# A change to a kernel

A Trainium2 kernel in raw Bass. Each change is traced through the code before it is run; then its result is given, and at the end why.

## The inputs

From the reference program:

~~~python
kernel_name = 'mk_conv_preact_d4_conv_nchw32_r4_824ed0'
~~~

The reference program's inputs, by name, type and shape:

~~~text
x: float32 [16, 32, 64, 64]
L0_conv_weights_r: float32 [4, 32, 32, 8, 16]
L0_conv_weights_i: float32 [4, 32, 32, 8, 16]
L1_conv_gain: float32 [1, 6]
L2_conv_weight: float32 [32, 32, 5, 5]
L3_conv_weights: float32 [32, 32, 64, 64]
~~~

## The kernel

This version passes the check below. Parts that the changes do not touch are left out, as marked.

~~~python
from contextlib import ExitStack
import numpy as np
import concourse.bass as bass
from concourse import mybir
F32 = mybir.dt.float32
F16 = mybir.dt.float16
I32 = mybir.dt.int32
ALU = mybir.AluOpType
ACT = mybir.ActivationFunctionType
AX = mybir.AxisListType
B, C, N = 16, 32, 64
P = 128
Q = B * C // P
IB = P // C
PIX = N * N
CH = 512
NCH = PIX // CH
ROWS = CH // N
SLOT = N // 2
# ... lines 20 to 25 left out
KX = sum(len(b) for b in L0_BLOCKS)
SLOT_AT = [[8 * (f // 2) + 2 * k + f % 2 for k in range(4)] for f in range(SLOT // 4)]
PS = 8
# ... lines 29 to 34 left out
START = 32
def constants():
# ... lines 37 to 45 left out
    fw = np.stack([np.cos(ang * np.outer(n, kt)), -np.sin(ang * np.outer(n, kt))], 1)
# ... lines 47 to 55 left out
    fw = np.stack([np.cos(ang * np.outer(n, s)), -np.sin(ang * np.outer(n, s))], 1)
# ... lines 57 to 63 left out
    out["l3_iw"] = two(iw[sum(SLOT_AT, [])].reshape(2 * SLOT, N))
    f0 = np.zeros((N, 2, N, 2))
    i0 = np.zeros((N, 2, N, 2))
    for half in range(2):
        for m in range(SLOT):
            at = half * SLOT + m
            if m:
                f0[:, half, at, 0], f0[:, half, at, 1] = np.cos(ang * n * m), -np.sin(ang * n * m)
                i0[at, 0, :, half], i0[at, 1, :, half] = 2 * np.cos(ang * n * m) / N, -2 * np.sin(ang * n * m) / N
            else:
                f0[:, half, at, 0], f0[:, half, at, 1] = 1.0, (-1.0) ** n
                i0[at, 0, :, half], i0[at, 1, :, half] = 1.0 / N, (-1.0) ** n / N
    out["l3_fh0"] = f0.transpose(0, 1, 3, 2).reshape(P, P)
    out["l3_ih0"] = i0.reshape(P, P)
# ... lines 78 to 86 left out
    r = np.sqrt(ky ** 2 + kx8 ** 2).astype(np.float32)
    r = np.clip(r / np.float32(np.sqrt(2.0 * (PS // 2) ** 2) + 1e-08), 0, 1).astype(f)
    centers = np.linspace(0.0, 1.0, NB)
    w = np.maximum(1.0 - np.abs(r[None] - centers[:, None]) / (1.0 / (NB - 1)), 0)
    w = w / (w.sum(0, keepdims=True) + 1e-08)
    out["l1_band"] = np.concatenate([w, w], 1)
    out["l1_high"] = np.concatenate([(r >= 0.6), (r >= 0.6)]).astype(f)[:, None]
    wide = np.zeros((P, 12 + 124 + IB + 124))
    for b in range(IB):
        wide[b * C:(b + 1) * C, 12 + 124 + b] = 1.0 / C
    out["l1_mean"] = wide
# ... lines 98 to 109 stand in the diff
    m = np.stack([np.stack([c, s], -1), np.stack([-s, c], -1)], 1)
    return m.reshape(2 * len(a), 2 * len(b))
class Program:
    def __init__(self, nc, ctx, ins, out):
        self.nc, self.ins, self.out, self.names = nc, ins, out, set()
        self.ctx = ctx
        self.X = self.sb(ctx, "X", [P, Q, PIX])
        self.ident = self.sb(ctx, "ident", [P, P])
        self.pair = self.sb(ctx, "pair", [P, P])
        self.bn = self.sb(ctx, "bn", [P, NCH, 6])
        self.mv = self.sb(ctx, "mv", [P, 2])
        self.st = self.sb(ctx, "st", [P, Q, 2])
        self.gm = self.sb(ctx, "gm", [P, Q, 2])
        self.var = self.sb(ctx, "var", [P, Q])
        self.sd = self.sb(ctx, "sd", [P, Q])
        self.rstd = self.sb(ctx, "rstd", [P, Q])
        self.shift = self.sb(ctx, "shift", [P, Q])
        self.eps = self.sb(ctx, "eps", [P, 2])
        self.banks = ctx.enter_context(nc.psum_tensor("bank", [P, 8, CH], F32))
        self.psum = [self.banks[:, i] for i in range(8)]
# ... lines 130 to 136 stand in the diff
    def sem(self, name):
        assert name not in self.names
        self.names.add(name)
        return self.ctx.enter_context(self.nc.semaphore(name))
    def keep_warm(self, pe, n):
        for _ in range(n):
            pe.transpose(self.psum[7][:, 0:P], self.ident[:], self.ident[:])
    def chunk_stats(self, dve, q, c, step):
        dve.sem_inc(self.pace, 1)
        dve.bn_stats(self.bn[:, c, :], self.X[:, q, c * CH:(c + 1) * CH]).then_inc(step, 1)
    def group_stats(self, dve, q, step):
        at = (NCH + 2) * q
        dve.wait_ge(step, at + NCH)
        dve.sem_inc(self.pace, 1)
        dve.bn_aggr(self.mv[:], self.bn[:].rearrange("p a b -> p (a b)")).then_inc(step, 1)
        dve.wait_ge(step, at + NCH + 1)
        dve.tensor_copy(self.st[:, q, 0:1], self.mv[:, 0:1])
        dve.scalar_tensor_tensor(self.st[:, q, 1:2], self.mv[:, 0:1], self.mv[:, 0:1], self.mv[:, 1:2],
                                 ALU.mult, ALU.add).then_inc(step, 1)
        dve.wait_ge(step, at + NCH + 2)
    def stats_stage(self, name, loads=(), copies=()):
        summed, read, deviation, done = (self.sem(f"{name}_{x}") for x in ("sum", "var", "dev", "norm"))
        gm, sm = self.gm, self.psum[0]
        const = self.sem(f"{name}_const")
        with self.nc.Block() as block:
            @block.sync
            def _(sp):
                for t, n in loads:
                    sp.dma_start(t[:], self.ins[n]).then_inc(const, 16)
                for to, of in copies:
                    sp.dma_start(to, of).then_inc(const, 16)
                if loads or copies:
                    sp.wait_ge(const, 16 * (len(loads) + len(copies)))
            @block.tensor
            def _(pe):
                pe.matmul(sm[:, 0:2 * Q], self.pair[:], self.st[:].rearrange("p q t -> p (q t)"),
# ... lines 173 to 187 left out
                dve.wait_ge(deviation, 1)
                dve.reciprocal(self.rstd[:], self.sd[:]).then_inc(done, 1)
                dve.wait_ge(done, 1)
                dve.scalar_tensor_tensor(self.shift[:], gm[:, :, 0], -1.0, self.rstd[:], ALU.mult, ALU.mult)
    def normalise(self, act, dst, q, c, ready, patches=False):
        to, of = dst[:, c * CH:(c + 1) * CH], self.X[:, q, c * CH:(c + 1) * CH]
        if patches:
            to = to.rearrange("p (a y x) -> p a y x", a=PS, x=PS)
            of = of.rearrange("p (y a x) -> p a y x", y=PS, x=PS)
        act.activation(to, of, ACT.Identity,
                       scale=self.rstd[:, bass.ds(q, 1)], bias=self.shift[:, bass.ds(q, 1)]).then_inc(ready, 1)
# ... lines 199 to 346 stand in the diff
        self.norm_by_act, self.norm_by_dve = norm_by_act, norm_by_dve
        self.by = [1 if j % 2 and rows_by_act else 0 for j in range(NCH)]
        self.fw, self.fh, self.fh0 = mats
        self.turned, self.turned_read, self.high, self.made, self.kept = (
            pr.sem(f"{name}_{n}") for n in ("turned", "turned_read", "high", "made", "kept"))
        self.ready = [pr.sem(f"{name}_ready{c}") for c in range(NCH)]
        self.rows_read = [pr.sem(f"{name}_rows_read{e}") for e in range(2)]
        self.S = len(slot_at)
        self.G = NCH + self.S
        self.RW = 2 * 2 * 4 * self.S
        self.src = pr.sb(ctx, f"{name}_src", [P, PIX])
        self.th, self.tl = ([pr.sb(ctx, f"{name}_{n}{p}", [P, CH], F16) for p in range(4)] for n in ("th", "tl"))
        self.rows = pr.sb(ctx, f"{name}_rows", [P, N, 2, 4 * self.S])
        self.ch, self.cl = (pr.sb(ctx, f"{name}_{n}", [P, IB, 4 * self.S, C], F16) for n in ("ch", "cl"))
    def wait_rows(self, pe, q, j):
        for e in range(2):
            n = self.by[:j + 1].count(e)
            if n:
                pe.wait_ge(self.rows_read[e], self.by.count(e) * q + n)
    def products(self, pe):
        ps, S, G, RW = self.pr.psum, self.S, self.G, self.RW
        AHEAD = 3
        def product(to, h, l, m):
            pe.matmul(to, h, m[:, 0], start=True, stop=False)
            pe.matmul(to, h, m[:, 1], start=False, stop=False)
            return pe.matmul(to, l, m[:, 0], start=False, stop=True)
        pe.sem_inc(self.turned, START)
        self.pr.keep_warm(pe, 7)
        with pe.Fori(0, Q) as q:
            def turn(j):
                pe.wait_ge(self.ready[j], q + 1)
                if j >= 4:
                    pe.wait_ge(self.turned_read, G * q + j - 3)
                for k in range(4):
                    at = (4 * j + k) * P
                    m = pe.transpose(ps[j % 4][:, k * P:(k + 1) * P], self.src[:, at:at + P], self.pr.ident[:])
                m.then_inc(self.turned, 1)
            for j in range(AHEAD):
                turn(j)
            for j in range(NCH):
                if j + AHEAD < NCH:
                    turn(j + AHEAD)
                pe.wait_ge(self.turned_read, G * q + j + 1)
# ... lines 390 to 397 left out
                m.then_inc(self.made, 1)
            self.wait_rows(pe, q, NCH - 1)
            def turn_columns(s):
                if s >= 4:
                    pe.wait_ge(self.turned_read, G * q + NCH + s - 3)
                for k in range(4):
                    m = pe.transpose(ps[s % 4][:, k * P:(k + 1) * P],
                                     self.rows[:, :, :, self.slot_at[s][k]].rearrange("p h r -> p (h r)"),
                                     self.pr.ident[:])
                m.then_inc(self.turned, 1)
            for s in range(AHEAD):
                turn_columns(s)
            for s in range(S):
                if s + AHEAD < S:
                    turn_columns(s + AHEAD)
                pe.wait_ge(self.turned_read, G * q + NCH + s + 1)
# ... lines 414 to 425 left out
                m.then_inc(self.made, 1)
    def copy_rows(self, eng, copy, q, j):
        eng.wait_ge(self.made, self.G * q + j + 1)
        copy(self.rows[:, ROWS * j:ROWS * j + ROWS].rearrange("p h r k -> p (h r k)"),
             self.pr.psum[4 + j % 4][:, 0:4 * self.RW]).then_inc(self.rows_read[self.by[j]], 1)
    def high_parts(self, act, keep):
        pr, ps, S, G = self.pr, self.pr.psum, self.S, self.G
        act.sem_inc(self.kept, START)
        def group(q, more):
# ... lines 435 to 438 left out
            for j in range(NCH):
                act.wait_ge(self.turned, START + G * q + j + 1)
                if j >= 4:
                    act.wait_ge(self.made, G * q + j - 3)
                act.copy(self.th[j % 4][:], ps[j % 4][:]).then_inc(self.high, 1)
# ... lines 444 to 449 left out
            def keep_filling(s):
                act.wait_ge(self.made, G * q + NCH + s + 1)
                keep(q, s).then_inc(self.kept, 1)
            for s in range(S):
                act.wait_ge(self.turned, START + G * q + NCH + s + 1)
# ... lines 455 to 466 left out
    def low_parts(self, dve):
        pr, ps, S, G = self.pr, self.pr.psum, self.S, self.G
# ... lines 469 to 472 left out
        def group(q, more):
# ... lines 474 to 476 left out
            for j in range(NCH):
                dve.wait_ge(self.high, G * q + j + 1)
                dve.tensor_tensor(self.tl[j % 4][:], ps[j % 4][:], self.th[j % 4][:], ALU.subtract
                                  ).then_inc(self.turned_read, 1)
                normalise_next(j)
                if j and not self.by[j - 1]:
                    self.copy_rows(dve, dve.tensor_copy, q, j - 1)
            if not self.by[NCH - 1]:
                self.copy_rows(dve, dve.tensor_copy, q, NCH - 1)
            for s in range(S):
                dve.wait_ge(self.high, G * q + NCH + s + 1)
                at = slice(4 * s, 4 * s + 4)
                dve.tensor_tensor(self.cl[:, :, at].rearrange("p b s c -> p s b c"),
                                  ps[s % 4][:].rearrange("p (s b c) -> p s b c", s=4, b=IB),
                                  self.ch[:, :, at].rearrange("p b s c -> p s b c"), ALU.subtract
                                  ).then_inc(self.turned_read, 1)
# ... lines 493 to 495 left out
        with dve.Fori(0, Q - 1) as q:
            group(q, True)
        group(Q - 1, False)
def l0_forward_stage(pr, filt, mats, xb, wb, w_loaded, xb_loaded):
    nc, ps = pr.nc, pr.psum
    negated, moved = pr.sem("f0_negated"), pr.sem("f0_moved")
    S = KT // 4
    with ExitStack() as ctx:
        fwd = Forward(pr, ctx, "f0", mats, [[S * k + s for k in range(4)] for s in range(S)],
                      False, {1: 0, 3: 1, 5: 2, 7: 3, 9: 4, 11: 5}, {8: 6, 10: 7})
        xm = pr.sb(ctx, "f0_xm", [P, 2, S, KX, 2, IB])
        with nc.Block() as block:
# ... lines 508 to 513 stand in the diff
                        sp.dma_start(wb[to:to + C, w // 2].rearrange("p o x y -> p (o x y)"),
                                     pr.ins[n][w].rearrange("i o x y -> i (o x y)")).then_inc(w_loaded, 16)
                with sp.Fori(0, Q - 1) as q:
                    sp.wait_ge(negated, S * q + S)
                    for part in range(2):
                        sp.dma_start(pr.xf[q, part].rearrange("c (s k) n -> s c (k n)", s=4),
                                     xm[:, part].rearrange("p s k r b -> p (s k r b)")).then_inc(moved, 16)
                    sp.wait_ge(moved, START + 32 * q + 32)
                    for w in range(4):
                        for part in range(2):
                            to = (w % 2 * 2 + part) * C
                            n = len(L0_BLOCKS[w])
                            sp.dma_start(xb[to:to + C, w // 2, q, :, 0:n].rearrange("c k x r b -> c k (x r b)"),
                                         pr.xf[q, part, :, :, L0_OFF[w] * 2 * IB:(L0_OFF[w] + n) * 2 * IB]
# ... lines 528 to 532 left out
            def last_group(eng, copy, blocks):
                eng.wait_ge(negated, S * Q)
                for w in blocks:
                    n = len(L0_BLOCKS[w])
                    for part in range(2):
                        to = (w % 2 * 2 + part) * C
                        for k in range(4):
                            copy(xb[to:to + C, w // 2, Q - 1, S * k:S * k + S, 0:n].rearrange(
                                "c s x r b -> c s (x r b)"),
                                xm[k * C:(k + 1) * C, part, :, L0_OFF[w]:L0_OFF[w] + n].rearrange(
                                    "c s x r b -> c s (x r b)"))
            @block.scalar
            def _(act):
                def keep(q, s):
                    if s == 0:
                        act.wait_ge(moved, START + 32 * q)
                    made = ps[4 + s % 4][:, 0:IB * 2 * KX].rearrange("p (b k r) -> p k r b", b=IB, r=2)
# ... lines 550 to 565 left out
def l0_mix_stage(pr, filt, xb, wb, w_loaded, xb_loaded, y):
    nc, ps = pr.nc, pr.psum
    mixed = pr.sem("m0_mixed")
    used = [len(b) for b in L0_BLOCKS]
    PAIR = 4 * K2
    seq = pr.sem("m0_seq")
    with ExitStack() as ctx:
        scaled = pr.sb(ctx, "c2_scaled", [P, C, KS * KS])
        parts = [pr.sb(ctx, f"c2_part{i}", [P, C, KS * KS], F16) for i in range(2)]
        with nc.Block() as block:
            @block.tensor
            def _(pe):
                pe.wait_ge(w_loaded, 16 * 8)
                pe.wait_ge(xb_loaded, 16 * 8 * (Q - 1))
                for t in range(KT // 4):
                    for n in range(PAIR):
                        for w in range(4):
# ... lines 583 to 586 left out
                            at = slice(w % 2 * 2 * C, (w % 2 + 1) * 2 * C)
                            last = pe.matmul(ps[m // 16][w * C:(w + 1) * C, m % 16 * 2 * B:(m % 16 + 1) * 2 * B],
                                             wb[at, w // 2, :, x, kt],
                                             xb[at, w // 2, :, kt, x].rearrange("p q r b -> p r q b"),
                                             start=True, stop=True)
                    last.then_inc(mixed, 1)
            def copy_out(copy, t, bank):
                for kt in (2 * bank, 2 * bank + 1):
                    for w in range(4):
                        copy(y[kt % 4 * C:(kt % 4 + 1) * C, t, L0_OFF[w]:L0_OFF[w] + used[w]].rearrange(
                            "p x r b -> p (x r b)"),
                            ps[bank][w * C:(w + 1) * C, kt % 2 * CH // 2:kt % 2 * CH // 2 + used[w] * 2 * B])
# ... lines 599 to 617 stand in the diff
    K = P // 2 if 2 * modes <= P // 2 else P
    SG = slots // 4
    HG = N // rows4 // 4
    AHEAD = 3
    per = CH // (rows4 * N)
    staged, turned, turned_read = (pr.sem(f"{name}_{n}") for n in ("staged", "turned", "turned_read"))
    made, made_read, turned2, turned2_read = (pr.sem(f"{name}_{n}") for n in
                                              ("made", "made_read", "turned2", "turned2_read"))
    pixels, added, step, stored = (pr.sem(f"{name}_{n}") for n in ("pixels", "added", "step", "stored"))
    padded = pr.sem(f"{name}_padded")
    out_groups = pr.out.rearrange("(q b) c h w -> q (b c) (h w)", b=IB)
    with ExitStack() as ctx:
        yq = pr.sb(ctx, f"{name}_yq", [P, SG, modes, 2, IB])
        cols = pr.sb(ctx, f"{name}_cols", [P, slots, IB, C])
        rows = pr.sb(ctx, f"{name}_rows", [P, N, slots, 2])
        tt = [pr.sb(ctx, f"{name}_tt{p}", [P, CH]) for p in range(4)]
        mh, mh0, mw = mats
        with nc.Block() as block:
            @block.sync
            def _(sp):
                if last:
                    with sp.Fori(0, Q) as q:
                        for part in range(4):
                            sp.wait_ge(added, START + NCH * q + NCH // 4 * (part + 1))
                            at = slice(part * PIX // 4, (part + 1) * PIX // 4)
                            sp.dma_start(out_groups[q][:, at], pr.X[:, q, at]).then_inc(stored, 16)
                    sp.wait_ge(stored, 16 * 4 * Q)
# ... lines 645 to 649 left out
            def _(pool):
                if K < P:
                    pool.memset(cols[K:P], 0.0).then_inc(padded, 1)
                else:
                    pool.sem_inc(padded, 1)
                with pool.Fori(1, Q) as q:
                    pool.wait_ge(turned, START + SG * q)
# ... lines 657 to 659 left out
            def _(pe):
                pe.sem_inc(turned, START)
                with pe.Fori(0, Q) as q:
                    def turn(s):
                        pe.wait_ge(staged, SG * q + s + 1)
                        if s >= 4:
                            pe.wait_ge(turned_read, SG * q + s - 3)
                        pe.sem_inc(pr.pace, 1)
                        for b in range(IB):
                            m = pe.transpose(ps[s % 4][0:K, b * P:(b + 1) * P],
                                             yq[:, s].rearrange("p k r b -> p (k r) b")[:, :, b], pr.ident[:])
                        m.then_inc(turned, 1)
# ... lines 672 to 674 left out
                    for s in range(SG):
                        if s + AHEAD < SG:
                            turn(s + AHEAD)
                        pe.wait_ge(turned_read, SG * q + s + 1)
                        if s < 4:
                            pe.wait_ge(added, START + NCH * q + s - 3)
                        else:
                            pe.wait_ge(made_read, SG * q + s - 3)
# ... lines 683 to 686 left out
                        m.then_inc(made, 1)
                    pe.wait_ge(made_read, SG * q + SG)
# ... lines 689 to 713 left out
            def _(dve):
                dve.sem_inc(added, START)
# ... lines 716 to 730 left out
            def _(act):
                with act.Fori(0, Q) as q:
                    def copy_columns(s):
                        act.wait_ge(turned, START + SG * q + s + 1)
                        act.copy(cols[0:K, 4 * s:4 * s + 4].rearrange("p s b o -> p b s o"),
                                 ps[s % 4][0:K, :].rearrange("p (b s o) -> p b s o", b=IB, s=4)
                                 ).then_inc(turned_read, 1)
                    for s in range(AHEAD):
                        copy_columns(s)
                    for s in range(SG):
                        if s + AHEAD < SG:
                            copy_columns(s + AHEAD)
                        act.wait_ge(made, SG * q + s + 1)
                        act.copy(rows[:, :, 4 * s:4 * s + 4, :].rearrange("p h s r -> p s h r"),
                                 ps[4 + s % 4][:].rearrange("p (s h r) -> p s h r", s=4, r=2)).then_inc(made_read, 1)
                    for g in range(HG):
# ... lines 747 to 749 left out
                        act.copy(tt[g % 4][:], ps[g % 4][:]).then_inc(turned2_read, 1)
def l1_edge_stage(pr, means, tables, edge, mm):
    nc, ps = pr.nc, pr.psum
    ready, window, meant = (pr.sem(f"e1_{n}") for n in ("ready", "window", "meant"))
    seq, root, picked, spread = (pr.sem(f"e1_{n}") for n in ("seq", "root", "picked", "spread"))
    zeroed, high = pr.sem("e1_zeroed"), pr.sem("e1_high")
    split = [pr.sem(f"e1_split{p}") for p in range(2)]
    HC = NCH // 2
    gained, mask, mats = (pr.sem(f"e1_{n}") for n in ("gained", "mask", "mats"))
    HALO = ROWS + 2
    with ExitStack() as ctx:
        src = pr.sb(ctx, "e1_src", [P, PIX])
# ... lines 762 to 775 left out
        with nc.Block() as block:
            @block.sync
            def _(sp):
                sp.dma_start(gain[:], pr.ins["L1_conv_gain"].rearrange("a n -> n a")).then_inc(gained, 16)
# ... lines 780 to 788 left out
            def _(pe):
# ... lines 790 to 794 left out
                with pe.Fori(0, Q // 2) as i:
                    for p in range(2):
                        q = 2 * i + p
                        pe.wait_ge(window, q + 1)
                        for s in range(NCH):
                            w = wq[p][:, 124 - B * s:124 - B * s + P]
                            pe.wait_ge(split[s % 2], START + HC * q + s // 2 + 1)
                            for part in (hi, lo16):
                                rows = part[:, q, :].rearrange("p (h w) -> p h w", w=N)
                                last = pe.matmul(ps[0][:], w, part[:, q, s * CH:(s + 1) * CH], start=False, stop=False,
                                                 skip_group_check=True)
                                if s > 0:
# ... lines 807 to 809 left out
                                    last = pe.matmul(ps[1][:, N:2 * N], above, rows[:, ROWS * s, :], start=False,
                                                     stop=False, skip_group_check=True)
                        last.then_inc(meant, 1)
                pe.wait_ge(gained, 16)
                pe.matmul(ps[4][:, 0:1], band[:], gain[:], start=True, stop=True).then_inc(mask, 1)
                pe.wait_ge(mats, 4)
# ... lines 816 to 818 left out
                for s in range(PS):
                    last = pe.matmul(ps[2][0:B, s * PS:(s + 1) * PS], pick[:, B * s:B * s + B], es[:],
                                     start=True, stop=True)
                last.then_inc(picked, 1)
                pe.wait_ge(seq, 18)
                for q in range(Q):
                    last = pe.matmul(ps[3][:, q * N:(q + 1) * N], spread_m[:, q * P:(q + 1) * P], eb[:],
                                     start=True, stop=True)
                last.then_inc(spread, 1)
            def low_part(eng, q, j):
                at = slice(j * CH, (j + 1) * CH)
                eng.wait_ge(high, NCH * q + j + 1)
                eng.tensor_tensor(lo16[:, q, at], src[:, at], hi[:, q, at], ALU.subtract).then_inc(split[j % 2], 1)
            @block.gpsimd
            def _(pool):
                pool.sem_inc(split[1], START)
# ... lines 835 to 898 left out
def l1_filter_stage(pr, mm, edge):
    nc, ps = pr.nc, pr.psum
    ready, turned = pr.sem("p1_ready"), pr.sem("p1_turned")
    turned_read, filtered, added, scaled = (pr.sem(f"p1_{n}") for n in ("turned_read", "filtered", "added", "scaled"))
    finished, step = pr.sem("p1_finished"), pr.sem("p1_step")
    with ExitStack() as ctx:
        src = pr.sb(ctx, "p1_src", [P, PIX])
        tt = [pr.sb(ctx, f"p1_tt{p}", [P, CH]) for p in range(2)]
        tmp = [pr.sb(ctx, f"p1_tmp{p}", [P, PS, PS * PS]) for p in range(2)]
        with nc.Block() as block:
            @block.tensor
            def _(pe):
                pe.sem_inc(turned, START)
                pr.keep_warm(pe, 6)
                with pe.Fori(0, Q) as q:
                    def turn(j):
                        pe.wait_ge(ready, NCH * q + j + 1)
                        if j >= 2:
                            pe.wait_ge(turned_read, NCH * q + j - 1)
                        for k in range(4):
                            m = pe.transpose(ps[j % 2][:, k * P:(k + 1) * P],
                                             src[:, (4 * j + k) * P:(4 * j + k + 1) * P], pr.ident[:])
                        m.then_inc(turned, 1)
# ... lines 922 to 980 left out
class Filter5:
    def __init__(self, pr, ctx):
        self.pr = pr
# ... lines 984 to 990 left out
        self.loaded, self.found, self.spread = (pr.sem(f"c2_{n}") for n in (
            "w_loaded", "w_found", "w_spread"))
    def load(self, sp):
        w = self.pr.ins["L2_conv_weight"].rearrange("o c y x -> c o (y x)")
        for i in range(4):
            sp.dma_start(self.raw[i * C:(i + 1) * C], w).then_inc(self.loaded, 16)
# ... lines 997 to 1039 left out
        for to, of in zip((self.high, self.low), parts):
# ... lines 1041 to 1045 left out
def l2_stage(pr, filt):
    nc, ps = pr.nc, pr.psum
    ready, padded, high, low = ([pr.sem(f"c2_{n}{b}") for b in range(IB)] for n in ("ready", "padded", "high", "low"))
    conv, added, step, scales = (pr.sem(f"c2_{n}") for n in ("conv", "added", "step", "scales"))
# ... lines 1050 to 1052 left out
    with ExitStack() as ctx:
        R = pr.sb(ctx, "c2_r", [P, IB, HP, HP])
        rh, rl = (pr.sb(ctx, f"c2_{n}", [P, Q, IB, HP, HP], F16) for n in ("rh", "rl"))
        nrm = pr.sb(ctx, "c2_nrm", [P, 2, Q])
        with nc.Block() as block:
# ... lines 1058 to 1083 left out
            def _(act):
                act.wait_ge(scales, 1)
                def group(q, pads):
                    def normalise(b):
                        at = slice(b * C, (b + 1) * C)
                        act.wait_ge(low[b], START + q)
                        for p in range(4 if pads else 2):
                            to, of = parity(q, b, p)
# ... lines 1092 to 1117 left out
            def _(pe):
                pr.keep_warm(pe, 26)
                for q in range(Q):
                    for n in range(TILES // 2):
                        pair, half = n % 2, n // 2
                        pe.wait_ge(added, START + 32 * q + 8 * n - 24)
                        terms = [(kx, t) for kx in range(3) for t in range(3)]
                        def product(odd, oy, ky, kx, t, rows, start, stop):
                            b = 2 * pair + odd
                            w = ((filt.high, filt.high, filt.low), (filt.high_odd, filt.high_odd, filt.low_odd))[odd][t]
                            d = (rh, rl, rh)[t]
                            y, x = HALF * half + 2 - ky, 2 - kx
                            return pe.matmul(ps[2 * n + (oy + odd) % 2][2 * oy * C:2 * (oy + 1) * C, :],
                                             w[rows, ky, kx, 2 * oy:2 * oy + 2].rearrange("p o c -> p (o c)"),
                                             d[rows, q, b, y:y + HALF, x:x + HN], start=start, stop=stop)
# ... lines 1133 to 1147 left out
            def _(dve):
                dve.sem_inc(added, START)
# ... lines 1150 to 1152 left out
                for b in range(IB):
                    at = slice(b * C, (b + 1) * C)
                    for p in range(2, 4):
                        to, of = parity(0, b, p)
# ... lines 1157 to 1160 left out
                with dve.Fori(0, Q) as q:
                    for n in range(TILES // 2):
                        half = n // 2
# ... lines 1164 to 1200 left out
def load_kernel_spectra(sp, pr, to, i, pair, loaded):
    for s2 in range(2):
        for part in range(2):
            at = (2 * s2 + part) * C
            sp.dma_start(to[at:at + C].rearrange("c j o k -> c j (o k)"),
                         pr.kf[2 * i + s2, pair * 2 * C:(pair + 1) * 2 * C, part].rearrange(
                             "(j c) t n -> c j (t n)", j=2)).then_inc(loaded, 16)
def l3_mix_stage(pr, xm, kf0, loaded):
    nc, ps = pr.nc, pr.psum
    PAIRS = SLOT // 8
    staged, mixed, mixed_read, fix, zeroed = (pr.sem(f"m3_{n}") for n in
                                              ("staged", "mixed", "mixed_read", "fix", "zeroed"))
    H = N // 2
    with ExitStack() as ctx:
        kf = [kf0, pr.sb(ctx, "m3_kf1", [P, 2, C, N])]
        xp = [pr.sb(ctx, f"m3_xp{p}", [P, 2, H, 2, 2 * B]) for p in range(2)]
        with nc.Block() as block:
# ... lines 1218 to 1224 left out
            def stage(dve, i, p, half, quadrants=(0, 1)):
                for j in quadrants:
                    for s2 in range(2):
# ... lines 1228 to 1232 left out
                        last = dve.tensor_scalar(im[:, :, 0:B], of[:, :, 1, :], -1.0, None, ALU.mult)
                return last
            @block.vector
            def _(dve):
                for half in range(2):
# ... lines 1238 to 1240 left out
                    stage(dve, 0, 0, half, (0,)).then_inc(fix, 1)
                    dve.wait_ge(fix, 3 * half + 1)
                    dve.memset(xp[half][0:C, 0, 0, 0, B:2 * B], 0.0).then_inc(fix, 1)
                    dve.memset(xp[half][C:2 * C, 0, 0, 0, 0:B], 0.0).then_inc(fix, 1)
                    dve.tensor_copy(xp[half][C:2 * C, 0, 0, 0, B:2 * B], xm[0:C, 0, H * half, 1, :]).then_inc(staged, 1)
                    stage(dve, 0, 0, half, (1,)).then_inc(staged, 1)
                for half in range(2):
                    dve.wait_ge(mixed, START + half + 1)
                    stage(dve, 0, 1, half).then_inc(staged, 2)
                with dve.Fori(1, PAIRS) as i:
                    for p in range(2):
                        for half in range(2):
                            dve.wait_ge(mixed, START + 4 * i + 2 * p + half - 1)
                            stage(dve, i, p, half).then_inc(staged, 2)
# ... lines 1255 to 1259 left out
            def _(pe):
                pe.sem_inc(mixed, START)
                pr.keep_warm(pe, 16)
                pe.wait_ge(zeroed, 2)
                with pe.Fori(0, PAIRS) as i:
                    for p in range(2):
                        pe.wait_ge(loaded[p], 64 * i + 64)
                        for half in range(2):
                            pe.wait_ge(mixed_read, START + 4 * i + 2 * p + half - 1)
                            for j in range(2):
                                pe.wait_ge(staged, 8 * i + 4 * p + 2 * half + j + 1)
                                pe.sem_inc(pr.pace, 1)
                                for m in range(H):
                                    at = (2 * p + j) * C
                                    last = pe.matmul(ps[4 * half + m // 8][at:at + C, m % 8 * N:(m % 8 + 1) * N],
# ... lines 1275 to 1277 left out
                            last.then_inc(mixed, 1)
            @block.scalar
            def _(act):
                act.sem_inc(mixed_read, START)
                with act.Fori(0, PAIRS) as i:
                    for p in range(2):
                        for half in range(2):
                            act.wait_ge(mixed, START + 4 * i + 2 * p + half + 1)
# ... lines 1286 to 1291 left out
def matrices(pr, ctx, shapes, dt=F32):
    tiles = [pr.sb(ctx, f"c_{n}", shape, dt) for n, shape in shapes]
    return tiles, [(t, n) for t, (n, _) in zip(tiles, shapes)]
def four_layers(nc, ins, out, stop=None):
    with ExitStack() as ctx:
        pr = Program(nc, ctx, ins, out)
        with ExitStack() as first:
            filt = Filter5(pr, first)
            with ExitStack() as layer:
# ... lines 1301 to 1305 left out
                with ExitStack() as inner:
                    w_loaded, xb_loaded = pr.sem("l0_weights"), pr.sem("l0_xb_loaded")
                    xb = pr.sb(inner, "l0_xb", [P, 2, Q, KT, K2, 2, IB])
# ... lines 1309 to 1327 left out
        with ExitStack() as layer:
            xm = pr.sb(layer, "xm", [P, SLOT // 4, N, 2, B])
            inv, inv_loads = matrices(pr, layer, [("l3_ih", [P, P]), ("l3_ih0", [P, P]), ("l3_iw", [P, P])])
            with ExitStack() as inner:
                kf0 = pr.sb(inner, "m3_kf0", [P, 2, C, N])
                loaded = [pr.sem(f"m3_load{p}") for p in range(2)]
                fwd, fwd_loads = matrices(pr, inner, [(n, [P, 2, P]) for n in ("l3_fw16", "l3_fh16", "l3_fh016")], F16)
                pr.stats_stage("n3", fwd_loads + inv_loads)
                l3_forward_stage(pr, fwd, xm, kf0, loaded[0])
                l3_mix_stage(pr, xm, kf0, loaded)
            inverse_stage(pr, "i3", xm, SLOT, N, inv, 2, True)
def dump(pr):
    s = pr.sem("dump")
    with pr.nc.Block() as block:
        @block.sync
        def _(sp):
            og = pr.out.rearrange("(q b) c h w -> q (b c) (h w)", b=IB)
            for q in range(Q):
                sp.dma_start(og[q], pr.X[:, q, :]).then_inc(s, 16)
            sp.wait_ge(s, 64)
_INS = ["x", "L0_conv_weights_r", "L0_conv_weights_i", "L1_conv_gain", "L2_conv_weight", "L3_conv_weights"]
def kernel(**inputs):
    import concourse.bacc as bacc
# ... lines 1351 to 1356 stand in the diff
    four_layers(nc, ins, out)
    r = run_bass_kernel_spmd(nc, [{f"in_{n}": a for n, a in arrays.items()}], core_ids=[0])
    return r.results[0]["out_y"]
~~~

## The check

Each version is built for the chip and then run in the instruction-level simulator with its race detector on. The run must end, and the outputs must be finite and agree with the reference within bounds. A version can fail by a data race, a semaphore race, a deadlock, NaN or inf, wrong values, a read of memory that it has not written, or a refusal by the build. The simulator fills memory that was never written with NaN and refuses most reads of bytes that still belong to an earlier tile. The race detector takes semaphore waits and drains, with what follows from them, as order. Queue order serves between TensorE's matmuls and transposes, except in the row-tile case below; on another engine it does not order a compute instruction's write after an earlier compute instruction's read, whatever the distance. It also counts as data races, when nothing orders them, two engines on one PSUM bank and 32-partition quadrant, reads included; two matmuls from different row tiles of one tiling mode into one bank and quadrant; and two Pool instructions in which different Q7 cores both read or both write the same 16 partitions, the cores being counted from each operand's start partition. A wait on an engine's compute instruction covers its earlier compute instructions. Most reads of SBUF or PSUM bytes last written under another tensor's name are refused, padding included.

## Change 1, to the kernel above

~~~diff
--- before.py
+++ after.py
@@ -98,12 +98,19 @@
     out["l1_pick"] = np.stack([np.eye(P)[:, 16 * s:16 * s + 16] for s in range(PS)], 1).reshape(P, P)
     out["l1_spread"] = np.concatenate([np.kron(np.eye(B)[:, IB * q:IB * q + IB], np.ones((1, C)))
                                        for q in range(Q)], 1)
+    out["ks_fw"] = np.tile(out["l3_fw"][0:N, 0:N].reshape(N, 2, SLOT)[:, :, sum(SLOT_AT, [])].reshape(N, N), (2, 1))
+    out["ks_fh"], out["ks_fh0"] = (np.tile(out[k].reshape(N, 2, P), (2, 1, 1)) for k in ("l3_fh", "l3_fh0"))
     out = {k: np.ascontiguousarray(v, np.float32) for k, v in out.items()}
     out |= {f"{k}16": out[k] for k in ("l3_fw", "l3_fh", "l3_fh0")}
     for k in ("l0_fw", "l0_fh", "l3_fw16", "l3_fh16", "l3_fh016"):
         high = out[k].astype(np.float16)
         out[k] = np.stack([high, (out[k] - high).astype(np.float16)], 1)
+    for k in ("l3_fw", "l3_fh", "l3_fh0"):
+        del out[k]
     return out
+def kernel_tiles(w):
+    w = w.reshape(C // IB, 2, 2, C // 2, 2, N, N)
+    return w.transpose(0, 4, 6, 3, 1, 2, 5).reshape(C // IB, P, PIX)
 def complex_matrix(a, b, sign):
     th = 2 * np.pi / N * np.outer(a, b)
     c, s = np.cos(th), sign * np.sin(th)
@@ -130,7 +137,7 @@
         self.zero = self.sb(ctx, "zero", [P, 1])
         self.pace = self.sem("pace")
         self.kf = nc.dram_tensor("kf", (SLOT // 4, P, 2, C // IB, IB * N), F32, kind="Internal").ap()
-        self.kf_stored = self.sem("kf_stored")
+        self.kf_stored = [self.sem(f"kf_stored{p}") for p in range(2)]
         self.xf = nc.dram_tensor("xf", (Q, 2, C, KT, KX * 2 * IB), F32, kind="Internal").ap()
     def sb(self, ctx, name, shape, dt=F32):
         return ctx.enter_context(self.nc.sbuf_tensor(name, shape, dt))
@@ -199,148 +206,132 @@
 def kernel_spectra_stage(pr, loads, filt):
     nc, ps = pr.nc, pr.psum
     tiles = C // IB
-    const, loaded = pr.sem("ks_const"), [[pr.sem(f"ks_load{p}{k}") for k in range(4)] for p in range(2)]
+    QUADS = SLOT // 4
+    const, loaded = pr.sem("ks_const"), [pr.sem(f"ks_load{p}") for p in range(2)]
     x_loaded, layer_const = pr.sem("ks_x"), pr.sem("ks_layer_const")
-    turned, turned_read = pr.sem("ks_turned"), pr.sem("ks_turned_read")
+    turned, rows_read = pr.sem("ks_turned"), pr.sem("ks_rows_read")
     made, made_read = pr.sem("ks_made"), pr.sem("ks_made_read")
     stored, step, eps = pr.kf_stored, pr.sem("ks_step"), pr.sem("ks_eps")
-    w_tiles = pr.ins["L3_conv_weights"].rearrange("(t o) c h w -> t (o c) (h w)", o=IB)
     x_groups = pr.ins["x"].rearrange("(q b) c h w -> q (b c) (h w)", b=IB)
     with ExitStack() as ctx:
-        spec = pr.sb(ctx, "ks_spec", [P, SLOT // 4, 2, IB, N])
-        src = [pr.sb(ctx, f"ks_src{p}", [P, PIX]) for p in range(2)]
-        tt = [pr.sb(ctx, f"ks_tt{p}", [P, CH]) for p in range(4)]
-        cols = pr.sb(ctx, "ks_cols", [P, IB, SLOT, C])
-        fw, fh, fh0 = (pr.sb(ctx, f"ks_{n}", [P, P]) for n in ("fw", "fh", "fh0"))
+        spec = [pr.sb(ctx, f"ks_spec{p}", [P, QUADS, 2, IB, N]) for p in range(2)]
+        src = [pr.sb(ctx, f"ks_src{p}", [P, C // 2, 2, P]) for p in range(2)]
+        rows = [pr.sb(ctx, f"ks_rows{p}", [P, 2, 2 * SLOT, C]) for p in range(2)]
+        fw = pr.sb(ctx, "ks_fw", [P, N])
+        fh, fh0 = (pr.sb(ctx, f"ks_{n}", [P, 2, P]) for n in ("fh", "fh0"))
         with nc.Block() as block:
             @block.sync
             def _(sp):
-                for t, n in ((pr.ident, "ident"), (pr.pair, "pair"), (fw, "l3_fw"), (fh, "l3_fh"), (fh0, "l3_fh0")):
+                for t, n in ((pr.ident, "ident"), (pr.pair, "pair"), (fw, "ks_fw"), (fh, "ks_fh"), (fh0, "ks_fh0")):
                     sp.dma_start(t[:], pr.ins[n]).then_inc(const, 16)
-                sp.sem_inc(x_loaded, START)
-                with sp.Fori(0, tiles // 2) as i:
+                def load(n, p):
+                    sp.dma_start(src[p][:].rearrange("p c m x -> p (c m x)"), pr.ins["L3_conv_weights"][n]
+                                 ).then_inc(loaded[p], 16)
+                for p in range(2):
+                    load(p, p)
+                with sp.Fori(0, Q - 1) as i:
+                    sp.dma_start(pr.X[:, i, :], x_groups[i]).then_inc(x_loaded, 16)
                     for p in range(2):
-                        sp.wait_ge(turned, START + 32 * i + 16 * p - 16)
-                        for k in range(4):
-                            at = slice(k * PIX // 4, (k + 1) * PIX // 4)
-                            sp.dma_start(src[p][:, at], w_tiles[2 * i + p][:, at]).then_inc(loaded[p][k], 16)
-                    sp.wait_ge(x_loaded, 16 * i + START)
-                    sp.dma_start(pr.X[:, i, :], x_groups[i]).then_inc(x_loaded, 16)
+                        sp.wait_ge(turned, START + 8 * i + 4 * p + 4)
+                        load(2 * i + p + 2, p)
+                sp.dma_start(pr.X[:, Q - 1, :], x_groups[Q - 1]).then_inc(x_loaded, 16)
                 filt.load(sp)
                 for t, n in loads:
                     sp.dma_start(t[:], pr.ins[n]).then_inc(layer_const, 16)
                 sp.wait_ge(layer_const, 16 * len(loads))
             @block.tensor
             def _(pe):
+                def transform_rows(n, p, m, nth):
+                    if m == 0:
+                        pe.wait_ge(loaded[p], 16 * nth + 16)
+                    for g in range(2):
+                        pe.wait_ge(rows_read, START + 8 * n + 4 * m + 2 * g - 2)
+                        for c in range(C // 4):
+                            for r in range(2):
+                                at = slice(r * N, (r + 1) * N)
+                                last = pe.matmul(ps[2 * g + r][:, c * N:(c + 1) * N], src[p][at, C // 4 * g + c, m], fw[at],
+                                                 start=True, stop=True)
+                        last.then_inc(turned, 1)
+                def transform_columns(n, p, u):
+                    if u == 0:
+                        pe.wait_ge(rows_read, START + 8 * n + 8)
+                    pe.wait_ge(made_read, START + 4 * n + u - 1)
+                    banks = [ps[4 + 2 * (u % 2) + j] for j in range(2)]
+                    def product(f, m, j, part, slots, mats):
+                        half, at = slice(j * N, (j + 1) * N), SLOT * part + 4 * f
+                        to = (f % 2 * 2 + m) * P
+                        return pe.matmul(banks[j][0:slots * C, to:to + P],
+                                         rows[p][half, m, at:at + slots].rearrange("p s c -> p (s c)"), mats[half, part],
+                                         start=part == 0, stop=part == 1)
+                    for f in (2 * u, 2 * u + 1):
+                        for m, part, j in np.ndindex(2, 2, 2):
+                            last = product(f, m, j, part, 4, fh)
+                    if u == 0:
+                        for m, part, j in np.ndindex(2, 2, 2):
+                            last = product(0, m, j, part, 1, fh0)
+                    last.then_inc(made, 1)
+                def tile(n, p, nth):
+                    transform_rows(n, p, 0, nth)
+                    for u in (0, 1):
+                        transform_columns(n - 1, 1 - p, u)
+                    transform_rows(n, p, 1, nth)
+                    for u in (2, 3):
+                        transform_columns(n - 1, 1 - p, u)
                 pe.sem_inc(turned, START)
+                pe.sem_inc(made, START)
                 pe.wait_ge(const, 16 * 5)
-                with pe.Fori(0, tiles // 2) as i:
-                    for p in range(2):
-                        forward_products(pe, pr, src[p], tt, cols, fw, fh, fh0, 32 * i + 16 * p,
-                                         turned, turned_read, made, made_read,
-                                         lambda j: pe.wait_ge(loaded[p][j // 2], 16 * i + 16))
+                for m in range(2):
+                    transform_rows(0, 0, m, 0)
+                with pe.Fori(0, tiles // 2 - 1) as i:
+                    tile(2 * i + 1, 1, i)
+                    tile(2 * i + 2, 0, i + 1)
+                tile(tiles - 1, 1, tiles // 2 - 1)
+                for u in range(4):
+                    transform_columns(tiles - 1, 1, u)
             @block.vector
             def _(dve):
                 dve.memset(pr.eps[:], GN_EPS).then_inc(eps, 1)
                 dve.memset(pr.zero[:], 0.0).then_inc(eps, 1)
                 filt.clear(dve)
+                dve.sem_inc(rows_read, START)
                 with dve.Fori(0, tiles // 2) as i:
                     for p in range(2):
-                        def stats(s):
+                        n = 2 * i + p
+                        for m in range(2):
                             if p == 1:
-                                if s == 0:
-                                    dve.wait_ge(x_loaded, START + 16 * i + 16)
-                                pr.chunk_stats(dve, i, s, step)
-                        copy_turned(dve, ps, tt, cols, 32 * i + 16 * p, turned, turned_read, made, stats)
+                                if m == 0:
+                                    dve.wait_ge(x_loaded, 16 * i + 16)
+                                for c in range(4 * m, 4 * m + 4):
+                                    pr.chunk_stats(dve, i, c, step)
+                            if m == 0:
+                                dve.wait_ge(made, START + 4 * n - 4)
+                            for g in range(2):
+                                dve.wait_ge(turned, START + 4 * n + 2 * m + g + 1)
+                                for r in range(2):
+                                    dve.tensor_copy(rows[p][:, m, :, C // 2 * g + r:C // 2 * (g + 1):2],
+                                                    ps[2 * g + r][:].rearrange("p (c n) -> p n c", n=N)
+                                                    ).then_inc(rows_read, 1)
                     pr.group_stats(dve, i, step)
                 filt.find_largest(dve)
             @block.scalar
             def _(act):
                 act.sem_inc(made_read, START)
-                act.sem_inc(stored, START)
+                for p in range(2):
+                    act.sem_inc(stored[p], START)
                 with act.Fori(0, tiles // 2) as i:
                     for p in range(2):
-                        base = 32 * i + 16 * p
-                        copy_rows(act, ps, src[p], base, made, made_read)
-                        for s in range(SLOT // 4):
-                            act.wait_ge(made, base + NCH + s + 1)
-                            if s == 0:
-                                act.wait_ge(stored, START + 64 * i + 32 * p)
-                            act.copy(spec[:, s].rearrange("p r o k -> p o r k"),
-                                     ps[4 + s % 4][:].rearrange("p (o r k) -> p o r k", o=IB, r=2)
-                                     ).then_inc(made_read, 1)
-                        act.wait_ge(made_read, START + base + 16)
+                        n = 2 * i + p
+                        act.wait_ge(stored[p], START + 32 * i)
+                        for u in range(4):
+                            act.wait_ge(made, START + 4 * n + u + 1)
+                            for j in range(2):
+                                c = act.copy(spec[p][:, 2 * u:2 * u + 2, :, j:IB:2].rearrange("p f t m k -> p f m t k"),
+                                             ps[4 + 2 * (u % 2) + j][:].rearrange("p (f m t k) -> p f m t k", f=2, m=2, t=2))
+                            c.then_inc(made_read, 1)
+                        act.wait_ge(made_read, START + 4 * n + 4)
                         for part in range(2):
-                            act.dma_start(pr.kf[:, :, part, 2 * i + p, :].rearrange("s p n -> p s n"),
-                                          spec[:, :, part].rearrange("p s o k -> p s (o k)")).then_inc(stored, 16)
-def forward_products(pe, pr, src, tt, cols, fw, fh, fh0, base, turned, turned_read, made, made_read,
-                     src_ready):
-    ps = pr.psum
-    def turn(j):
-        src_ready(j)
-        if j >= 4:
-            pe.wait_ge(turned_read, base + j - 3)
-        for k in range(4):
-            m = pe.transpose(ps[j % 4][:, k * P:(k + 1) * P], src[:, (4 * j + k) * P:(4 * j + k + 1) * P], pr.ident[:])
-        m.then_inc(turned, 1)
-    def rows(j):
-        pe.wait_ge(turned_read, base + j + 1)
-        pe.wait_ge(made_read, START + base + j - 3)
-        for k in range(4):
-            m = pe.matmul(ps[4 + j % 4][:, k * P:(k + 1) * P], tt[j % 4][:, k * P:(k + 1) * P], fw[:],
-                          start=True, stop=True)
-        m.then_inc(made, 1)
-    AHEAD = 3
-    for j in range(AHEAD):
-        turn(j)
-    for j in range(NCH):
-        if j + AHEAD < NCH:
-            turn(j + AHEAD)
-        rows(j)
-    spectra = src[:].rearrange("p (k s) -> p k s", s=SLOT)
-    def turn_columns(s):
-        if s == 0:
-            pe.wait_ge(made_read, START + base + NCH)
-        if s >= 4:
-            pe.wait_ge(turned_read, base + NCH + s - 3)
-        for k in range(4):
-            m = pe.transpose(ps[s % 4][:, k * P:(k + 1) * P], spectra[:, :, SLOT_AT[s][k]], pr.ident[:])
-        m.then_inc(turned, 1)
-    def columns(s):
-        pe.wait_ge(turned_read, base + NCH + s + 1)
-        if s >= 4:
-            pe.wait_ge(made_read, START + base + NCH + s - 3)
-        for b in range(IB):
-            m = pe.matmul(ps[4 + s % 4][:, b * P:(b + 1) * P],
-                          cols[:, b, 4 * s:4 * s + 4].rearrange("p s c -> p (s c)"),
-                          fh[:], start=True, stop=True)
-        if s == 0:
-            for b in range(IB):
-                m = pe.matmul(ps[4][0:C, b * P:(b + 1) * P], cols[:, b, 0], fh0[:],
-                              start=True, stop=True)
-        m.then_inc(made, 1)
-    for s in range(AHEAD):
-        turn_columns(s)
-    for s in range(SLOT // 4):
-        if s + AHEAD < SLOT // 4:
-            turn_columns(s + AHEAD)
-        columns(s)
-def copy_turned(dve, ps, tt, cols, base, turned, turned_read, made, after=lambda s: None):
-    for j in range(NCH):
-        dve.wait_ge(turned, START + base + j + 1)
-        if j >= 4:
-            dve.wait_ge(made, base + j - 3)
-        dve.tensor_copy(tt[j % 4][:], ps[j % 4][:]).then_inc(turned_read, 1)
-    for s in range(SLOT // 4):
-        dve.wait_ge(turned, START + base + NCH + s + 1)
-        dve.tensor_copy(cols[:, :, 4 * s:4 * s + 4].rearrange("p b s c -> p s b c"),
-                        ps[s % 4][:].rearrange("p (s b c) -> p s b c", s=4, b=IB)).then_inc(turned_read, 1)
-        after(s)
-def copy_rows(act, ps, src, base, made, made_read, after=lambda j: None):
-    for j in range(NCH):
-        act.wait_ge(made, base + j + 1)
-        act.copy(src[:, j * CH:(j + 1) * CH], ps[4 + j % 4][:]).then_inc(made_read, 1)
-        after(j)
+                            act.dma_start(pr.kf[:, :, part, n, :].rearrange("s p n -> p s n"),
+                                          spec[p][:, :, part].rearrange("p s o k -> p s (o k)")).then_inc(stored[p], 16)
 class Forward:
     def __init__(self, pr, ctx, name, mats, slot_at, rows_by_act, norm_by_act, norm_by_dve):
         self.pr, self.slot_at = pr, slot_at
@@ -508,6 +499,8 @@
             @block.sync
             def _(sp):
                 sp.sem_inc(moved, START)
+                for p in range(2):
+                    sp.wait_ge(pr.kf_stored[p], START + 16 * (C // IB))
                 for w in range(4):
                     for part, n in enumerate(("L0_conv_weights_r", "L0_conv_weights_i")):
                         to = (w % 2 * 2 + part) * C
@@ -599,19 +592,22 @@
             @block.vector
             def _(dve):
                 filt.lay_out(dve, scaled, parts, seq)
-                dve.wait_ge(pr.kf_stored, START + 32 * (C // IB))
+                for p in range(2):
+                    dve.wait_ge(pr.kf_stored[p], START + 16 * (C // IB))
                 for t in range(KT // 4):
                     dve.wait_ge(mixed, t + 1)
                     copy_out(dve.tensor_copy, t, 2 * t)
             @block.scalar
             def _(act):
-                act.wait_ge(pr.kf_stored, START + 32 * (C // IB))
+                for p in range(2):
+                    act.wait_ge(pr.kf_stored[p], START + 16 * (C // IB))
                 for t in range(KT // 4):
                     act.wait_ge(mixed, t + 1)
                     copy_out(act.copy, t, 2 * t + 1)
             @block.gpsimd
             def _(pool):
-                pool.wait_ge(pr.kf_stored, START + 32 * (C // IB))
+                for p in range(2):
+                    pool.wait_ge(pr.kf_stored[p], START + 16 * (C // IB))
                 pool.memset(y[:, :, KX:].rearrange("p s x r b -> p s (x r b)"), 0.0)
 def inverse_stage(pr, name, y, slots, modes, mats, rows4, last):
     nc, ps = pr.nc, pr.psum
@@ -1351,6 +1347,7 @@
     from concourse.bass_utils import run_bass_kernel_spmd
     nc = bacc.Bacc("TRN2", target_bir_lowering=False, num_devices=1)
     arrays = {n: np.ascontiguousarray(inputs[n]) for n in _INS} | constants()
+    arrays["L3_conv_weights"] = np.ascontiguousarray(kernel_tiles(arrays["L3_conv_weights"]))
     ins = {n: nc.dram_tensor(f"in_{n}", a.shape, F16 if a.dtype == np.float16 else F32, kind="ExternalInput").ap()
            for n, a in arrays.items()}
     out = nc.dram_tensor("out_y", (B, C, N, N), F32, kind="ExternalOutput").ap()
~~~

### Trace

1. The hunks in order:
 - `constants`: adds `ks_fw`, `ks_fh`, `ks_fh0`, deletes the fp32 `l3_fw`, `l3_fh`, `l3_fh0`. Adds the host function `kernel_tiles`.
 - `Program`: `kf_stored` becomes two semaphores.
 - `kernel_spectra_stage`: two `spec`, two `src`, two `rows`; matmuls replace transposes in banks 0-3, column products use banks 4-7; `turned`, `rows_read`, `made`, `made_read`, `loaded[p]`, `x_loaded`, `stored[p]` are recounted. `forward_products`, `copy_turned`, `copy_rows` go.
 - `l0_forward_stage`: SP waits for both `kf_stored`.
 - `l0_mix_stage`: three engines wait for both.
 - `kernel`: the weights are permuted on the host.

2. Host layout. `reshape(8, 2, 2, 16, 2, 64, 64)` splits output channel o = 4t + 2a + b, input channel 2c + r, then h, x. `transpose(0, 4, 6, 3, 1, 2, 5)` gives t, (r x), (c a b h): shape (8, 128, 4096). `src[p]` is [128, 16, 2, 128], so index m is a and the last 128 is (b h). The load shapes agree.

3. Row transform. `src[p][at, C // 4 * g + c, m]` is [64 x, 128 (b h)], and `fw[at]` is [64, 64]. The output is [(b h), (part slot)] in columns 64c of bank 2g+r. Eight c fill 512 columns. The copy writes channels `C // 2 * g + r:C // 2 * (g + 1):2`: for g=1, r=1, these are 17, 19, ..., 31, eight of them, equal to 2(8g+c)+r. `ks_fw` permutes columns by `sum(SLOT_AT, [])`, so position 4f+k holds slot `SLOT_AT[f][k]`, which the removed `spectra[:, :, SLOT_AT[s][k]]` selected. The visible stack on axis 1 puts part before slot, matching `reshape(N, 2, SLOT)`.

4. Column transform. The old product contracted 128 rows ordered (h, part). Does `fh.reshape(N, 2, P)` preserve that? Yes; index `part` picks the matching 64 rows, and the tile makes a copy for partitions 64-127. `rows[p][half, m, at:at + slots]` has b=j. Parts 0 and 1 accumulate with `start=part == 0`. For one m, bank j sees part 0 then part 1 before the next region starts, while the other j is in another bank. So the bit clearing of a start, a whole bank by quadrants in the Trainium skill's PSUM page, never interrupts an open group.

5. Slot 0 is then redone by `product(0, m, j, part, 1, fh0)` into partitions 0:32 of the same columns, after the four-slot groups closed. It overwrites, then accumulates part 1. Contraction 64 by 32 output partitions is a shape `l0_mix_stage` also issues. Values close.

6. Row tiles. Could two row tiles meet in one bank? Rows r=0/1 write banks 2g and 2g+1; j=0/1 write banks 4+2(u%2)+j. Each bank keeps one row tile, the `fh0` products included. The increment rides on the last matmul, r=1 or j=1, and the check lets a wait cover earlier instructions; the tensor engine page says matmuls complete in program order.

7. Banks 0-3. `rows_read` grows 8 per tile, two per (m, g). PE waits START+8n+4m+2g-2. n=0: START-2, START, START+2, START+4; the third is the first reuse of banks 0-1 and needs two copies. n=1, m=0, g=0: START+6, covering tile 0's m=1, g=0. n=7, m=1, g=1: START+60, covering m=0, g=1 of tile 7. Exact.

8. `rows[p]` reuse. DVE waits `made` START+4n-4 at m=0: n=2 gives START+4, all of tile 0's columns. n=7 gives START+24, tile 5. PE reads rows of tile n-1 only after `rows_read` START+8n. PE issues columns(n-2) during tile n-1, before anything that tile n's copies need, so there is no cycle.

9. Banks 4-7. `made_read` rises once per u. PE waits START+4n+u-1: unit U=4n+u reuses banks of U-2, whose copies bring START+U-1. Exact for U=2 (START+1) and U=31 (START+30). ACT's increment is on j=1, after j=0 on the same queue, and is covered.

10. `src` and `loaded`. SP waits START+8i+4p+4 before `load(2 * i + p + 2, p)`. i=0, p=0: START+4, tile 0's four turned groups. i=2, p=1: START+24, tile 5, then load 7. PE waits 16·nth+16, with nth=i for odd tiles and i+1 for even ones; the last is 64 on `loaded[1]`. Each load is issued after the preceding load was waited for, so increments cannot mix.

11. `x_loaded` lost its wait between DMAs. Can X[1]'s increments meet DVE's wait for 16? X[1] is issued after `turned` reaches START+8, i.e. tile 1, m=1, g=1. That matmul waits `rows_read` START+12, which needs tile 1's m=0 copies, and these follow `dve.wait_ge(x_loaded, 16 * i + 16)` in DVE order. So the first wait has already passed. The last X follows START+24, which requires START+44 in `rows_read`, after DVE's wait for 48. The removed wait is replaced transitively.

12. Statistics. m=0 issues chunks 0-3 and m=1 chunks 4-7, only at p=1. Eight increments plus two in `group_stats` match its base of 10 per q.

13. `spec[p]` and `stored[p]`. ACT waits START+32i before overwriting; two DMAs of 16 per tile give that. The DMAs follow `made_read` START+4n+4. The final value is START+128 = START+16·8, as all later waits ask.

14. ACT's new copy has output f, m, t, k with steps 512, 128, 256, 1: four free dims that do not merge. Is it encodable? The Trainium skill's SBUF page describes an operand as a start address with a 4-D tensor layout and a separate channel count, so four fit that description. Its DVE page names a narrower three-pattern layout for `tensor_tensor` only; for ACTIVATE it does not say. This stays a residual risk. Source order (f m t k) and destination IB index 2m+j agree with o = 4t+2m+j.

15. `spec` memory after the stage closes. It was 16 KiB, now 32 KiB, with DMAs possibly still reading it. `xb` alone is 2·4·16·8·2·4·4 = 32 KiB if `K2` is 8. SP's added wait precedes its writes of `wb` and `xb`. Does `last_group` write `xb` before that? It waits `negated` at S·Q, and `keep` for q=3 waits `moved` START+96, whose DMAs SP issues after its wait. `y` is written only after `kf_stored`. The exact allocation order is in omitted lines, so an earlier write under `spec[1]` cannot be excluded, but none is printed.

16. Space. The stage had 16+32+8+16+1.5 = 73.5 KiB and has 32+32+32+0.25+2 = 98.25 KiB. With X at 64 KiB this is about 162 KiB before small tensors, `filt` and layer tables, which cannot be summed from the printed lines; 208 KiB are usable.

17. Names. `ks_*` inputs are created before the float conversion; the `16` copies are made before the deletion. No printed line reads a deleted name or removed function.

18. Weighing: counts, layout and ordering close. The riskiest new access is X[i+1]'s load sharing `x_loaded`, closed by the PE wait on `rows_read` behind DVE's wait. What remains is the four-dim ACT operand and unseen allocation under `spec[1]`. The forecast is a pass.

Verdict before the run: it passes the check (chance of passing: 77 in 100).

### Result

The version passed the check. It also gave the right result on a Trainium2 chip.

## Why change 1 passed

A near version failed with a data race:

~~~text
RaceCondition: Single-core race (core 0)
WRITE(l0_xb) without proper synchronization with prior op READ(ks_spec1) that updates kf_stored1 to 144, but this WRITE only waited on kf_stored1 >= 128. Both are SDMA packets (numbered per (queue, engine) ring, over the whole run, in the order their producers registered them): prior is packets on HWDGE queue of Activation (qActDynamicHW) engines 0,1,2,3,4,5,6,7,8,9,10,11,12,13,14,15 (#14 on engine 0); current is packets on HWDGE queue of SP (qSPDynamicHW) engines 0,1,2,3,4,5,6,7,8,9,10,11,12,13,14,15 (#35 on engine 0): different DMA queues, and nothing but a waited semaphore orders packets ac [cut]
[cut]
~~~

From that version to this one:

~~~diff
--- before.py
+++ after.py
@@ -500,4 +500,6 @@
             def _(sp):
                 sp.sem_inc(moved, START)
+                for p in range(2):
+                    sp.wait_ge(pr.kf_stored[p], START + 16 * (C // IB))
                 for w in range(4):
                     for part, n in enumerate(("L0_conv_weights_r", "L0_conv_weights_i")):
~~~

The easiest place to break was the hand-over from `kernel_spectra_stage` to layer 0. `spec` is now two 16 KiB buffers, read by ACT's DMAs into `pr.kf`, and the stage itself does not wait for the last ones. The near version's message shows that `l0_xb` occupies bytes of `ks_spec1`. It lacked SP's loop `sp.wait_ge(pr.kf_stored[p], START + 16 * (C // IB))`.

Its prior read raises `kf_stored1` to 144 = START + 7·16, the seventh of eight DMAs on that semaphore: tile 7, part 0. The writer knew only 128. That is likely inherited from ACT's `act.wait_ge(stored[p], START + 32 * i)` at i=3, which covers tiles 1, 3 and 5. The waits on `negated` and `moved` before the `xb` DMAs add nothing about these reads.

The deciding rule is in the message, "nothing but a waited semaphore orders packets" on different DMA queues; the Trainium skill's DMA page agrees that only the full completion count orders DMAs. The added wait asks for 32 + 128 = 160 on both semaphores before SP issues its weight and `xb` DMAs. `last_group` is covered as well: `keep` at q=3 waits `moved` START+96, reached only by DMAs behind SP's wait. DVE, ACT and Pool wait for both semaphores in `l0_mix_stage`.

The trace in hindsight. The forecast was right. Step 15 decided it: it saw that DMAs might still read `spec[1]` and named SP's added wait, and step 13 gave the final count START+128. Step 18 nevertheless ranked the `x_loaded` sharing as riskiest; the near run shows `spec[1]` was the exposed place.



Step 15 rested on left-out lines for `KT`, `K2` and the allocation order, and step 16 on an incomplete space sum. The result settles that the build fits, that the four-dimension ACT copy of step 14 is accepted, and that the simulator finds no unordered write under `spec[1]`. The chip result shows right output there.

To carry over. When a change enlarges or doubles a buffer that DMAs read until after its stage ends, check that each engine or DMA queue writing the next stage's tensors over those bytes is ordered after the full final count of every completion semaphore, not the count needed for slot reuse.
